# A change to a kernel

A Trainium2 kernel in raw Bass. Each change is traced through the code before it is run; then its result is given, and at the end why.

## The inputs

From the reference program:

~~~python
kernel_name = 'mk_adaln_d1_jaxref_r2_e56152'
_drawn_inputs = setup_inputs
def setup_inputs(seed: int=0):
    np.random.seed(seed)
    _w = jnp.asarray
    def _L0_attn_setup():
        import jax, jax.numpy as jnp
        import numpy as np
        EPS = 1e-12
        key = jax.random.key(seed)
        k1, k2 = jax.random.split(key)
        b, n, d = (4, 2048, 512)
        x = jax.random.normal(k1, (b, n, d), dtype=jnp.float32)
        W_qkva = jax.random.normal(k2, (3 * d, d), dtype=jnp.float32) * 0.02
        gamma = jnp.ones((d,), dtype=jnp.float32)
        return {'x': x, 'W_qkva': W_qkva, 'gamma': gamma}
    _L0_attn_in = _L0_attn_setup()
    def _L0_ffn_setup():
        import jax, jax.numpy as jnp
        import numpy as np
        BLOCK = 16
        _GRID = jnp.array([0.0, 0.5, 1.0, 1.5, 2.0, 3.0, 4.0, 6.0], dtype=jnp.float32)
        _MID = jnp.array([0.25, 0.75, 1.25, 1.75, 2.5, 3.5, 5.0], dtype=jnp.float32)
        def fp4_quant_dequant(x):
            shape = x.shape
            xb = x.reshape(shape[:-1] + (shape[-1] // BLOCK, BLOCK))
            scale = jnp.max(jnp.abs(xb), axis=-1, keepdims=True) / 6.0
            scale = jnp.maximum(scale, jnp.float32(1e-12))
            xn = xb / scale
            idx = jnp.searchsorted(_MID, jnp.abs(xn))
            q = _GRID[idx] * jnp.sign(xn) * scale
            return q.reshape(shape)
        def fp4_linear(x, w):
            xq = fp4_quant_dequant(x)
            wq = fp4_quant_dequant(w)
            return jnp.einsum('bsk,nk->bsn', xq, wq)
        key = jax.random.key(seed)
        k1, k2, k3, k4 = jax.random.split(key, 4)
        H, I = (512, 1408)
        x = jax.random.normal(k1, (4, 2048, H), dtype=jnp.float32)
        w_gate = jax.random.normal(k2, (I, H), dtype=jnp.float32) * 0.02
        w_up = jax.random.normal(k3, (I, H), dtype=jnp.float32) * 0.02
        w_down = jax.random.normal(k4, (H, I), dtype=jnp.float32) * 0.02
        return {'x': x, 'w_gate': w_gate, 'w_up': w_up, 'w_down': w_down}
    _L0_ffn_in = _L0_ffn_setup()
    _L0_c = _w((lambda *s: np.random.randn(*s).astype(np.float32) * 0.05)(2, 512))
    _L0_wmod = _w((lambda *s: np.random.randn(*s).astype(np.float32) * 0.05)(512, 6 * 512) * 512 ** (-0.5))
    _d = {'L0_attn_x': _L0_attn_in['x'], 'L0_attn_W_qkva': _L0_attn_in['W_qkva'], 'L0_attn_gamma': _L0_attn_in['gamma'], 'L0_ffn_w_gate': _L0_ffn_in['w_gate'], 'L0_ffn_w_up': _L0_ffn_in['w_up'], 'L0_ffn_w_down': _L0_ffn_in['w_down'], 'L0_c': _L0_c, 'L0_wmod': _L0_wmod}
    _x0 = _d['L0_attn_x']
    _d['L0_attn_x'] = jax.random.normal(jax.random.fold_in(jax.random.key(seed), 1), (2, 4096, 512), dtype=_x0.dtype)
    del _x0
    return _d
def setup_inputs(seed=0):
    import zlib
    import numpy as np
    out = dict(_drawn_inputs(seed))
    spreads = {'L0_attn_gamma': (1.0, 0.6)}
    factors = {'L0_ffn_w_gate': 2.689}
    for name, (base, spread) in spreads.items():
        noise = np.random.default_rng([zlib.crc32(name.encode()), seed]).standard_normal(out[name].shape)
        drawn = base * np.exp(spread * noise) if base else spread * noise
        out[name] = jnp.asarray(drawn.astype(out[name].dtype))
    for name, factor in factors.items():
        out[name] = (out[name] * factor).astype(out[name].dtype)
    return out
~~~

## The kernel

This version passes the check below. Parts that the changes do not touch are left out, as marked.

~~~python
from contextlib import ExitStack
import concourse.bass as bass
from concourse import mybir
ALU = mybir.AluOpType
ACT = mybir.ActivationFunctionType
AX = mybir.AxisListType
F32 = mybir.dt.float32
F16 = mybir.dt.float16
I32 = mybir.dt.int32
P = 128
LN_EPS = 1e-5
NORM_EPS = 1e-12
SCALE_EPS = 1e-12
BLOCK = 16
EXPONENT = 0x7F800000
HALF_BIT = 0x00400000
U_BITS = 10
X_BITS = 14
H_BITS = 12
MAGIC = 1.5 * 2.0 ** 22
Z_FACTOR = 2.0 ** 22 - 1.0
def adaln_block_kernel(nc, x, w_qkva, gamma, w_gate, w_up, w_down, c, w_mod, out):
    B, S, D = x.shape
    F = w_gate.shape[0]
    KD = D // P
    KF = F // P
    GT = 512
    NJ = GT // P
    NG = S // GT
    NT = S // P
    CH = D // P
    NQ = 3 * CH
    CHUNKS = [(s, min(GT, F - s)) for s in range(0, F, GT)]
    NC = len(CHUNKS)
    NBX, NBF = D // BLOCK, F // BLOCK
    ARENA = 24576
    assert D == GT and F % P == 0 and NC == 3 and NG % 2 == 0 and NT % 2 == 0
    x1_dram = nc.dram_tensor("x1_scratch", (B, S, D), F32, kind="Internal").ap()
    mod_dram = nc.dram_tensor("modulation_scratch", (5, B, D), F32, kind="Internal").ap()
# ... lines 40 to 43 left out
    with ExitStack() as ctx:
        def sb(name, shape, dt=F32):
            return ctx.enter_context(nc.sbuf_tensor(name, shape, dt))
        def sem(name):
            return ctx.enter_context(nc.semaphore(name))
# ... lines 49 to 58 left out
        NV = (B + 1) * KD
# ... lines 60 to 64 left out
        def col(name, n=1):
            if name not in cols:
                cols[name] = (sum(k for _, k in cols.values()), n)
            at, n = cols[name]
            assert at + n <= 56
            return small[:, at:at + n]
        arena = sb("arena", [P, ARENA])
        used = [0]
        def view(n):
            used[0] += n
            assert used[0] <= ARENA, used[0]
            return arena[:, used[0] - n:used[0]]
        bank = [ctx.enter_context(nc.psum_tensor(f"bank{n}", [P, 512], F32)) for n in range(8)]
        LEAD = 3
        def wait(eng, s, value):
            if not (isinstance(value, int) and value <= 0):
                eng.wait_ge(s, value)
# ... lines 82 to 108 left out
        uT[1] = view(KD * GT).bitcast(F16).rearrange("p (h j k t) -> p h j k t", h=2, j=NJ, k=KD)
        mixT = [view(CH * GT).rearrange("p (c t) -> p c t", c=CH) for _ in range(2)]
        xr = view(NJ * D).rearrange("p (j d) -> p j d", j=NJ)
        w_raw, w_exp = view(F), view(F)
        w_half = w_exp.bitcast(F16).rearrange("p (h n) -> p h n", h=2)
        w_s = view(NBF)
        w_r = view(NBF)
        decay = [view(GT) for _ in range(2)]
# ... lines 117 to 155 left out
        decay_ready, state_ready, mix_ready = sem("decay_ready"), sem("state_ready"), sem("mix_ready")
        mix_turned, x1_ready = sem("mix_turned"), sem("x1_ready")
        w_loaded = sem("w_loaded")
        w_amax_ready, w_s_ready, w_r_ready, w_z_ready = sem("w_amax_ready"), sem("w_s_ready"), sem("w_r_ready"), sem("w_z_ready")
        w_exp_ready, w_y_ready, w_t_ready, w_n_ready = sem("w_exp_ready"), sem("w_y_ready"), sem("w_t_ready"), sem("w_n_ready")
        w_sn_ready, w_dq_ready = sem("w_sn_ready"), sem("w_dq_ready")
        w_hi_ready, w_lo_ready, wT_loaded = sem("w_hi_ready"), sem("w_lo_ready"), sem("wT_loaded")
        NGA = B * NG
        q_bank, kv_bank, a_bank, t_bank = bank[0:2], bank[2:4], bank[4:6], bank[6:8]
        ROWS = ((1, one_ca, 1.0), (0, sa, 0.0), (4, one_cb, 1.0), (3, sbb, 0.0), (5, gb, 0.0))
        NROW, NMIX = len(ROWS), 2
        def mod_row(part):
            return wmod[0:B, part, 0, :]
        def keep_row(eng, n, kept):
            eng.dma_start(mod_dram[n], mod_row(ROWS[n][0])).then_inc(kept, 16)
        def spread_row(eng, n, loaded):
            eng.dma_start(ROWS[n][1][:, :, :], mod_dram[n].unsqueeze(0).broadcast_to([P, B, D])).then_inc(loaded, 16)
        assert KF == (B - 1) * NG + LEAD and CH == NG - LEAD - 1
        W_TURNS = 4
        W_TIMES = (-1, 0, 0, 2, 2)
        W_LATE = {0: (2, 3, 3, 3, 3), 1: (1, 2, 2, 3, 3), 2: (0, 1, 1, 2, 2)}
# ... lines 177 to 182 left out
        def w_width(kind):
            return 2 * D if kind == "gate, up" else F
        used[0] = KD * 6 * D
        xn_in = [view(D) for _ in range(2)]
        xn = [view(D) for _ in range(2)]
        y_x, e_x = view(D), view(D)
        x_half = [view(D).bitcast(F16).rearrange("p (h d) -> p h d", h=2) for _ in range(2)]
        xT = [view(D).bitcast(F16).rearrange("p (h k t) -> p h k t", h=2, k=KD) for _ in range(2)]
        s_x = [view(NBX) for _ in range(2)]
# ... lines 192 to 194 left out
        r_h, sn_h = view(NBF), [view(NBF) for _ in range(2)]
# ... lines 196 to 202 left out
        h_half = [view(F).bitcast(F16).rearrange("p (h d) -> p h d", h=2) for _ in range(2)]
        hT = [view(F).bitcast(F16).rearrange("p (h k t) -> p h k t", h=2, k=KF) for _ in range(2)]
        used[0] = 4 * NJ * D
        y_h, e_h = view(F), view(F)
        BN, MEAN, VAR, RSTD, MR, SMAX, TWO_P, PH, DSC, HK = (slice(0, 6), slice(6, 7), slice(7, 8), slice(8, 9),
                                                         slice(9, 10), slice(10, 11), slice(11, 12), slice(12, 13),
                                                         slice(13, 14), slice(14, 15))
        NTA = B * NT
# ... lines 211 to 216 left out
        f_bn_ready, f_mv_ready, f_var_ready = sem("f_bn_ready"), sem("f_mv_ready"), sem("f_var_ready")
        f_rstd_ready, f_mr_ready, f_shift_ready = sem("f_rstd_ready"), sem("f_mr_ready"), sem("f_shift_ready")
        f_xhat_ready, f_cb_ready, f_adaln_ready = sem("f_xhat_ready"), sem("f_cb_ready"), sem("f_adaln_ready")
        xq_amax_ready, xq_scale_ready, xq_recip_ready = sem("xq_amax_ready"), sem("xq_scale_ready"), sem("xq_recip_ready")
        xq_z_ready, xq_y_ready, xq_exponent_ready = sem("xq_z_ready"), sem("xq_y_ready"), sem("xq_exponent_ready")
        xq_sum_ready, xq_grid_ready, xq_minus_scale_ready = sem("xq_sum_ready"), sem("xq_grid_ready"), sem("xq_minus_scale_ready")
        xq_ready, x_hi_ready, x_lo_ready = sem("xq_ready"), sem("x_hi_ready"), sem("x_lo_ready")
        gate_ready, up_ready, silu_gate_ready = sem("gate_ready"), sem("up_ready"), sem("silu_gate_ready")
        hidden_ready, hq_amax_ready, hq_scale_ready = sem("hidden_ready"), sem("hq_amax_ready"), sem("hq_scale_ready")
        hq_recip_ready, hq_largest_ready, hq_two_over_p_ready = sem("hq_recip_ready"), sem("hq_largest_ready"), sem("hq_two_over_p_ready")
        hq_p_ready, hq_z_ready, hq_y_ready = sem("hq_p_ready"), sem("hq_z_ready"), sem("hq_y_ready")
        hq_exponent_ready, hq_sum_ready, hq_grid_ready = sem("hq_exponent_ready"), sem("hq_sum_ready"), sem("hq_grid_ready")
        hq_factor_ready, hq_minus_scale_ready, hq_ready = sem("hq_factor_ready"), sem("hq_minus_scale_ready"), sem("hq_ready")
        down_scale_ready, h_hi_ready, h_lo_ready = sem("down_scale_ready"), sem("h_hi_ready"), sem("h_lo_ready")
        down_ready, gated_ready, x2_ready = sem("down_ready"), sem("gated_ready"), sem("x2_ready")
        with nc.Block() as block:
# ... lines 233 to 261 left out
                def load_maximum(raw, src, w):
                    sp.dma_start(raw.rearrange("p (n k) -> p n k", k=src.shape[1]),
                                 src.rearrange("(n p) k -> p n k", p=P)).then_inc(raw_loaded[w], 16)
# ... lines 265 to 276 left out
                def group(i, p, b, first, last, kind):
                    if b == B - 1 and last:
                        sp.wait_ge(ssq_ready, NJ * NGA)
                        for t in range(2):
                            sp.dma_start(xn_in[t], x1_tile[t]).then_inc(x_in_loaded[t], 16)
                    if kind:
                        wait(sp, w_lo_ready, i)
                        if kind == "gate, up":
                            sp.dma_start(w_raw[:, 0:D], w_gate_tile[i]).then_inc(w_loaded, 16)
                            sp.dma_start(w_raw[:, D:2 * D], w_up_tile[i]).then_inc(w_loaded, 16)
                        else:
                            sp.dma_start(w_raw[:, 0:D], w_down_tile[i - KF][:, 0:D]).then_inc(w_loaded, 16)
                            sp.dma_start(w_raw[:, D:F], w_down_tile[i - KF][:, D:F]).then_inc(w_loaded, 16)
                    if not (isinstance(i, int) and i + 2 >= NGA):
                        sp.wait_ge(ssq_ready, NJ * (i + 1))
                        sp.dma_start(xs[p], x_group[i + 2]).then_inc(xs_loaded[p], 16)
                    if not (b == 0 and first):
                        sp.wait_ge(x1_ready, NJ * i)
                        sp.dma_start(x1_group[i - 1], xr).then_inc(x1_stored, 16)
                        sp.wait_ge(x1_stored, 16 * i)
                    sp.dma_start(xr, x_group[i]).then_inc(xr_loaded, 16)
                    if not (b == B - 1 and last):
                        turn_u(i + 1, 1 - p)
                    if kind:
                        sp.wait_ge(w_lo_ready, i + 1)
                        sp.nop(nofuse=True)
                        for src, dst in w_turns(i, kind):
                            sp.dma_start(dst, src, transpose=True).then_inc(wT_loaded, 16)
# ... lines 305 to 318 left out
                def load_residual(i, p):
                    wait(sp, x2_ready, i - 1)
                    sp.dma_start(x_res[p], x1_tile[i]).then_inc(x_res_loaded[p], 16)
                def store(i, p):
                    sp.wait_ge(x2_ready, i + 1)
                    sp.dma_start(out_tile[i], gated[p]).then_inc(out_stored[p], 16)
# ... lines 325 to 357 left out
            def _(pool):
# ... lines 359 to 409 left out
                def group(i, p, b, first, last, kind):
                    start = b == 0 and first
                    if not (b == B - 1 and last):
                        adaln(i + 1, 1 - p, b + last)
                    if start:
                        pool.wait_ge(wmax_ready, 4)
                        pool.partition_all_reduce(col("w_max", 4), col("w_part", 4), P,
                                                  bass.bass_isa.ReduceOp.max).then_inc(wmax_all, 1)
                        pool.wait_ge(wk_ready, 1)
                    if kind:
                        w_scales(i, kind)
                        w_dequantise(i, kind)
# ... lines 422 to 432 left out
                def ffn_adaln(i, p, b):
                    pool.wait_ge(f_xhat_ready, i + 1)
                    pool.tensor_tensor(xn[p], xn[p], one_cb[:, b, :], ALU.mult).then_inc(f_cb_ready, 1)
                    pool.wait_ge(f_cb_ready, i + 1)
                    pool.tensor_tensor(xn[p], xn[p], sbb[:, b, :], ALU.add).then_inc(f_adaln_ready, 1)
                def xq(i, p, b):
# ... lines 439 to 441 left out
                    pool.wait_ge(xq_minus_scale_ready, i + 1)
                    pool.wait_ge(xq_grid_ready, i + 1)
                    pool.tensor_tensor(xn[p].rearrange("p (b k) -> p b k", k=BLOCK),
                                       e_x.rearrange("p (b k) -> p b k", k=BLOCK),
                                       sn_x[p].unsqueeze(2).broadcast_to([P, NBX, BLOCK]), ALU.mult).then_inc(xq_ready, 1)
                def h_scales(i, p):
                    pool.wait_ge(hq_two_over_p_ready, i + 1)
                    wait(pool, hq_ready, i - 1)
                    pool.tensor_tensor(fst[:, p, HK], fst[:, p, TWO_P], h_minus[:, 0:1], ALU.mult).then_inc(hq_factor_ready, 1)
                    pool.wait_ge(hq_factor_ready, i + 1)
                    pool.tensor_tensor(sn_h[p], s_h[p], fst[:, p, HK].broadcast_to([P, NBF]),
                                       ALU.mult).then_inc(hq_minus_scale_ready, 1)
                    pool.wait_ge(hq_p_ready, i + 1)
                    wait(pool, gated_ready, i - 1)
                    pool.tensor_tensor(fst[:, p, DSC], fst[:, p, PH], col("down_scale"), ALU.mult).then_inc(down_scale_ready, 1)
                def ffn_add_x(i, p):
                    pool.wait_ge(gated_ready, i + 1)
                    wait(pool, x_res_loaded[p], 8 * (i - p) + 16)
                    pool.tensor_tensor(gated[p], gated[p], x_res[p], ALU.add).then_inc(x2_ready, 1)
# ... lines 461 to 481 left out
            def _(act):
# ... lines 483 to 492 left out
                def squares(i, p):
                    for j in range(NJ):
                        act.wait_ge(h_ready, NJ * i + j + 1)
                        act.activation(xs[p][:, j, :], u[:, j, :], ACT.Square,
                                       accum_out=ssq[:, p, j:j + 1]).then_inc(ssq_ready, 1)
                def u_hi(i, p):
                    act.wait_ge(rnorm_ready, i + 1)
                    wait(act, uT_loaded[1 - p], 8 * (i + p))
                    for j in range(NJ):
                        act.activation(u_half[:, 0, j, :], u[:, j, :], ACT.Copy,
                                       scale=rnorm[:, p, j:j + 1]).then_inc(u_hi_ready, 1)
                def decays(i, m):
                    act.wait_ge(a_ready, CH * i + m + 1)
                    wait(act, state_ready, CH * i + m - 1)
                    act.activation(decay[m % 2], a_bank[m % 2][:, :], ACT.Sigmoid,
                                   scale=col("qkva_scale")).then_inc(decay_ready, 1)
                def w_y(i, kind):
                    act.wait_ge(w_exp_ready, i + 1)
                    n = w_width(kind)
                    act.activation(w_raw[:, 0:n], w_raw[:, 0:n], ACT.Copy, scale=2.0 ** -22).then_inc(w_y_ready, 1)
                def w_hi(i, kind):
                    act.wait_ge(w_dq_ready, i + 1)
                    n = w_width(kind)
                    act.activation(w_half[:, 0, 0:n], w_raw[:, 0:n], ACT.Copy).then_inc(w_hi_ready, 1)
                act.wait_ge(gamma_scaled, 1)
                for n in range(KD * 3):
# ... lines 519 to 526 left out
                def ffn_apply(i, p):
                    act.wait_ge(f_shift_ready, i + 1)
                    wait(act, x_in_loaded[p], 8 * (i - p) + 16)
                    wait(act, x_lo_ready, i - 1)
                    act.activation(xn[p], xn_in[p], ACT.Identity, scale=fst[:, p, RSTD],
                                   bias=fst[:, p, MR]).then_inc(f_xhat_ready, 1)
                def y_of_x(i, p):
                    act.wait_ge(xq_z_ready, i + 1)
                    wait(act, xq_grid_ready, i)
                    act.activation(y_x, xn[p], ACT.Copy, scale=2.0 ** -22).then_inc(xq_y_ready, 1)
                def x_hi(i, p):
                    act.wait_ge(xq_ready, i + 1)
                    wait(act, xT_loaded[p], 8 * (i - p))
                    act.activation(x_half[p][:, 0, :], xn[p], ACT.Copy).then_inc(x_hi_ready, 1)
                def silu(i, p, b, n):
                    at, w = CHUNKS[n]
                    act.wait_ge(gate_ready, NC * i + n + 1)
                    if n == 0:
                        wait(act, h_lo_ready, i - 1)
                    act.activation(h[p][:, at:at + w], g_bank[n][:, 0:w], ACT.Silu,
                                   scale=col("gate_scale", B)[:, b:b + 1]).then_inc(silu_gate_ready, 1)
                def h_hi(i, p):
                    act.wait_ge(hq_ready, i + 1)
                    wait(act, hT_loaded[p], 8 * (i - p))
                    act.activation(h_half[p][:, 0, :], h[p], ACT.Copy).then_inc(h_hi_ready, 1)
                def y_of_h(i, p):
                    act.wait_ge(hq_z_ready, i + 1)
                    wait(act, hq_grid_ready, i)
                    act.activation(y_h, h[p], ACT.Copy, scale=2.0 ** -22).then_inc(hq_y_ready, 1)
                def group(i, p, b, first, last, kind):
                    more = not (b == B - 1 and last)
                    y_at, hi_at = W_LATE.get(i, W_TIMES)[1::2] if isinstance(i, int) else W_TIMES[1::2]
                    def weights(at):
                        if kind and at == y_at:
                            w_y(i, kind)
                        if kind and at == hi_at:
                            w_hi(i, kind)
                    decays(i, 0)
                    if more:
                        apply(i + 1, 1 - p)
                    else:
                        ffn_apply(0, 0)
                        ffn_apply(1, 1)
                    weights(0)
                    if more:
                        squares(i + 1, 1 - p)
                    decays(i, 1)
                    if more:
                        u_hi(i + 1, 1 - p)
                    else:
                        y_of_x(0, 0)
                    weights(1)
                    decays(i, 2)
                    weights(2)
                    if not more:
                        x_hi(0, 0)
                        y_of_x(1, 1)
                    decays(i, 3)
                    weights(3)
                act.wait_ge(ffn_rows_kept, 16 * (NROW - NMIX))
# ... lines 587 to 589 left out
                def tile(i, p, b, first, last, b2, b3):
# ... lines 591 to 593 left out
                        h_hi(i - 1, 1 - p)
                    silu(i, p, b, 1)
                    silu(i, p, b, 2)
                    y_of_h(i, p)
                    if b2 is not None:
                        y_of_x(i + 2, p)
                    if not (b == B - 1 and last):
                        silu(i + 1, 1 - p, b + last, 0)
                    if b3 is not None:
# ... lines 603 to 651 left out
                def product_a(i, p, m):
                    if m == 0:
                        wait(pe, uT_loaded[p], 8 * (i - p) + 16)
                    wait(pe, mix_ready, CH * i + m - 1)
                    product(i, p, m, 2, a_bank, a_ready)
                def product_kv(i, p, m):
                    product(i, p, m, 1, kv_bank, kv_ready)
                def product_q(i, p, m):
                    product(i, p, m, 0, q_bank, q_ready)
# ... lines 661 to 669 left out
                def group(i, p, b, first, last, kind):
                    product_a(i, p, 0)
                    product_kv(i, p, 0)
                    product_q(i, p, 0)
                    if not (b == 0 and first):
                        turn_mix(i - 1, 1 - p, (0, 1))
                    product_a(i, p, 1)
                    product_kv(i, p, 1)
                    if not (b == 0 and first):
                        turn_mix(i - 1, 1 - p, (2, 3))
                    product_q(i, p, 1)
                    for m in range(2, CH):
                        product_a(i, p, m)
                        product_kv(i, p, m)
                        product_q(i, p, m)
# ... lines 685 to 729 left out
            def _(dve):
                step = [0]
                def then(ins):
                    step[0] += 1
                    ins.then_inc(setup_step, 1)
                    dve.wait_ge(setup_step, step[0])
                def stats(i, p):
                    wait(dve, xs_loaded[p], 8 * (i - p) + 16)
                    wait(dve, shift_ready, i - 1)
                    for j in range(NJ):
                        dve.bn_stats(bn[:, p, j, :], xs[p][:, j, :]).then_inc(bn_ready, 1)
                def mean_var(i, p):
                    for j in range(NJ):
                        dve.bn_aggr(mv[:, p, j, :], bn[:, p, j, :]).then_inc(mv_ready, 1)
# ... lines 744 to 796 left out
                def weight_max(w, raw):
                    dve.wait_ge(raw_loaded[min(w, 2)], 16 if w < 2 else 32)
                    dve.tensor_reduce(col("w_part", 4)[:, w:w + 1], raw, AX.X, ALU.max,
                                      apply_absolute_value=True).then_inc(wmax_ready, 1)
# ... lines 801 to 851 left out
                def w_blocks(n):
                    return w_raw[:, 0:n].rearrange("p (b k) -> p b k", k=BLOCK)
                def w_normalise(i, kind):
# ... lines 855 to 861 left out
                    dve.tensor_scalar(w_s[:, 0:nb], w_s[:, 0:nb], 1.0 / 6.0, SCALE_EPS, ALU.mult,
                                      ALU.max).then_inc(w_s_ready, 1)
                    dve.wait_ge(w_s_ready, i + 1)
                    dve.reciprocal(w_r[:, 0:nb], w_s[:, 0:nb]).then_inc(w_r_ready, 1)
                    dve.wait_ge(w_r_ready, i + 1)
                    dve.scalar_tensor_tensor(w_blocks(n), w_blocks(n), Z_FACTOR,
                                             w_r[:, 0:nb].unsqueeze(2).broadcast_to([P, nb, BLOCK]),
                                             ALU.mult, ALU.mult).then_inc(w_z_ready, 1)
                    dve.wait_ge(w_z_ready, i + 1)
                    wait(dve, wT_loaded, 16 * W_TURNS * i)
                    dve.tensor_scalar(w_exp[:, 0:n].bitcast(I32), w_raw[:, 0:n].bitcast(I32), EXPONENT, HALF_BIT,
                                      ALU.bitwise_and, ALU.bitwise_or).then_inc(w_exp_ready, 1)
                def w_round(i, kind):
                    n = w_width(kind)
                    dve.wait_ge(w_y_ready, i + 1)
                    dve.scalar_tensor_tensor(w_raw[:, 0:n], w_exp[:, 0:n], MAGIC, w_raw[:, 0:n], ALU.max,
                                             ALU.add).then_inc(w_t_ready, 1)
                    dve.wait_ge(w_t_ready, i + 1)
                    dve.scalar_tensor_tensor(w_raw[:, 0:n], w_exp[:, 0:n], MAGIC, w_raw[:, 0:n], ALU.max,
                                             ALU.subtract).then_inc(w_n_ready, 1)
                def w_lo(i, kind):
                    dve.wait_ge(w_hi_ready, i + 1)
                    n = w_width(kind)
                    dve.tensor_tensor(w_half[:, 1, 0:n], w_raw[:, 0:n], w_half[:, 0, 0:n], ALU.subtract).then_inc(w_lo_ready, 1)
                def ffn_stats(i, p):
                    st = fst[:, p, :]
                    wait(dve, x_in_loaded[p], 8 * (i - p) + 16)
                    wait(dve, f_xhat_ready, i - 1)
                    dve.bn_stats(st[:, BN], xn_in[p]).then_inc(f_bn_ready, 1)
                def ffn_mean_var(i, p):
                    dve.bn_aggr(fst[:, p, 6:8], fst[:, p, BN]).then_inc(f_mv_ready, 1)
                def blocks(t):
                    return t.rearrange("p (b k) -> p b k", k=BLOCK)
# ... lines 895 to 899 left out
                def x_scale(i, p):
                    dve.wait_ge(xq_amax_ready, i + 1)
                    dve.tensor_scalar(s_x[p], s_x[p], 1.0 / 6.0, SCALE_EPS, ALU.mult, ALU.max).then_inc(xq_scale_ready, 1)
                def x_recip(i, p):
                    dve.wait_ge(xq_scale_ready, i + 1)
                    dve.reciprocal(r_x, s_x[p]).then_inc(xq_recip_ready, 1)
                def x_z(i, p):
                    dve.wait_ge(xq_recip_ready, i + 1)
                    dve.scalar_tensor_tensor(blocks(xn[p]), blocks(xn[p]), Z_FACTOR,
                                             r_x.unsqueeze(2).broadcast_to([P, NBX, BLOCK]),
                                             ALU.mult, ALU.mult).then_inc(xq_z_ready, 1)
                def x_exponent(i, p):
                    dve.wait_ge(xq_z_ready, i + 1)
                    wait(dve, xq_ready, i)
                    dve.tensor_scalar(e_x.bitcast(I32), xn[p].bitcast(I32), EXPONENT, HALF_BIT,
                                      ALU.bitwise_and, ALU.bitwise_or).then_inc(xq_exponent_ready, 1)
                def x_magic(i, p):
                    dve.wait_ge(xq_exponent_ready, i + 1)
                    dve.wait_ge(xq_y_ready, i + 1)
                    dve.scalar_tensor_tensor(y_x, e_x, MAGIC, y_x, ALU.max, ALU.add).then_inc(xq_sum_ready, 1)
                def x_round(i, p):
                    dve.wait_ge(xq_sum_ready, i + 1)
                    dve.scalar_tensor_tensor(e_x, e_x, MAGIC, y_x, ALU.max, ALU.subtract).then_inc(xq_grid_ready, 1)
                def quantise_x(i, p):
                    for step in (x_max, x_scale, x_recip, x_z, x_exponent, x_magic, x_round):
                        step(i, p)
                def x_lo(i, p):
                    dve.wait_ge(x_hi_ready, i + 1)
                    dve.tensor_tensor(x_half[p][:, 1, :], xn[p], x_half[p][:, 0, :], ALU.subtract).then_inc(x_lo_ready, 1)
                def hidden(i, p, b, n):
                    at, w = CHUNKS[n]
                    dve.wait_ge(silu_gate_ready, NC * i + n + 1)
                    dve.wait_ge(up_ready, NC * i + n + 1)
                    dve.scalar_tensor_tensor(h[p][:, at:at + w], up_bank[n][:, 0:w], col("up_scale", B)[:, b:b + 1],
                                             h[p][:, at:at + w], ALU.mult, ALU.mult).then_inc(hidden_ready, 1)
# ... lines 935 to 939 left out
                def h_scale(i, p):
                    dve.wait_ge(hq_amax_ready, i + 1)
                    dve.tensor_scalar(s_h[p], s_h[p], 1.0 / 6.0, SCALE_EPS, ALU.mult, ALU.max).then_inc(hq_scale_ready, 1)
                def h_largest(i, p):
                    dve.wait_ge(hq_scale_ready, i + 1)
                    wait(dve, down_scale_ready, i - 1)
                    dve.tensor_reduce(fst[:, p, SMAX], s_h[p], AX.X, ALU.max).then_inc(hq_largest_ready, 1)
                def h_recip(i, p):
                    dve.wait_ge(hq_scale_ready, i + 1)
                    dve.reciprocal(r_h, s_h[p]).then_inc(hq_recip_ready, 1)
                def h_power(i, p):
                    st = fst[:, p, :]
                    dve.wait_ge(hq_largest_ready, i + 1)
                    dve.tensor_scalar(st[:, TWO_P].bitcast(I32), st[:, SMAX].bitcast(I32), EXPONENT, EXPONENT,
                                      ALU.bitwise_and, ALU.bitwise_xor).then_inc(hq_two_over_p_ready, 1)
                    dve.tensor_scalar(st[:, PH].bitcast(I32), st[:, SMAX].bitcast(I32), EXPONENT, None,
                                      ALU.bitwise_and).then_inc(hq_p_ready, 1)
                def h_z(i, p):
                    dve.wait_ge(hq_recip_ready, i + 1)
                    dve.scalar_tensor_tensor(blocks(h[p]), blocks(h[p]), Z_FACTOR,
                                             r_h.unsqueeze(2).broadcast_to([P, NBF, BLOCK]),
                                             ALU.mult, ALU.mult).then_inc(hq_z_ready, 1)
                def h_exponent(i, p):
                    dve.wait_ge(hq_z_ready, i + 1)
                    dve.tensor_scalar(e_h.bitcast(I32), h[p].bitcast(I32), EXPONENT, HALF_BIT,
                                      ALU.bitwise_and, ALU.bitwise_or).then_inc(hq_exponent_ready, 1)
                def h_magic(i, p):
                    dve.wait_ge(hq_exponent_ready, i + 1)
                    dve.wait_ge(hq_y_ready, i + 1)
                    dve.scalar_tensor_tensor(y_h, e_h, MAGIC, y_h, ALU.max, ALU.add).then_inc(hq_sum_ready, 1)
                def h_round(i, p):
                    dve.wait_ge(hq_sum_ready, i + 1)
                    dve.scalar_tensor_tensor(e_h, e_h, MAGIC, y_h, ALU.max, ALU.subtract).then_inc(hq_grid_ready, 1)
                def h_quantised(i, p):
                    dve.wait_ge(hq_grid_ready, i + 1)
                    dve.wait_ge(hq_minus_scale_ready, i + 1)
                    dve.tensor_tensor(blocks(h[p]), blocks(e_h), sn_h[p].unsqueeze(2).broadcast_to([P, NBF, BLOCK]),
                                      ALU.mult).then_inc(hq_ready, 1)
                def h_lo(i, p):
                    dve.wait_ge(h_hi_ready, i + 1)
                    dve.tensor_tensor(h_half[p][:, 1, :], h[p], h_half[p][:, 0, :], ALU.subtract).then_inc(h_lo_ready, 1)
                def gate_out(i, p, b):
                    dve.wait_ge(down_ready, i + 1)
# ... lines 983 to 986 left out
                def first_stats(i):
                    ffn_stats(i, i % 2)
                    dve.wait_ge(f_bn_ready, i + 1)
                    ffn_mean_var(i, i % 2)
                def group(i, p, b, first, last, kind):
                    more, start = not (b == B - 1 and last), b == 0 and first
                    two_more = not (isinstance(i, int) and i + 2 >= NGA)
                    times = W_LATE.get(i, W_TIMES) if isinstance(i, int) else W_TIMES
                    def weights(at):
                        for step, when in ((w_normalise, times[0]), (w_round, times[2]), (w_lo, times[4])):
                            if kind and at == when:
                                step(i, kind)
                    weights(-1)
                    mix(i, p, b, 0, first)
                    if start:
                        weight_max(0, raw_gate)
                    else:
                        add_x(i - 1, (0, 1))
                    if not more:
                        first_stats(0)
                        first_stats(1)
                        finish_modulation()
                    weights(0)
                    if not start:
                        add_x(i - 1, (2, 3))
                    mix(i, p, b, 1, first)
                    if start:
                        weight_max(1, raw_up)
                    if more:
                        u_lo(i + 1, 1 - p)
                    else:
                        quantise_x(0, 0)
                        first_stats(2)
                    weights(1)
                    if start:
                        weight_max(2, raw_down[0])
                        weight_max(3, raw_down[1])
                    mix(i, p, b, 2, first)
                    if start:
                        weight_scales()
                    weights(2)
                    if not more:
                        x_lo(0, 0)
                        quantise_x(1, 1)
                    if two_more:
                        stats(i + 2, p)
                    mix(i, p, b, 3, first)
                    if two_more:
                        mean_var(i + 2, p)
                    weights(3)
# ... lines 1037 to 1039 left out
                def tile(i, p, b, first, last, b2, b3):
# ... lines 1041 to 1050 left out
                    def x_step(step):
                        if b2 is not None:
                            step(i + 2, p)
# ... lines 1054 to 1057 left out
                    h_recip(i, p)
                    x_step(x_recip)
                    h_largest(i, p)
                    x_step(x_z)
                    h_power(i, p)
                    h_z(i, p)
                    x_step(x_exponent)
                    if b3 is not None:
                        ffn_stats(i + 3, 1 - p)
                    h_exponent(i, p)
                    x_step(x_magic)
                    h_magic(i, p)
                    if b3 is not None:
                        ffn_mean_var(i + 3, 1 - p)
                    x_step(x_round)
                    if not (b == B - 1 and last):
                        hidden(i + 1, 1 - p, b + last, 0)
                    h_round(i, p)
# ... lines 1076 to 1081 left out
_INS = ['L0_attn_x', 'L0_attn_W_qkva', 'L0_attn_gamma', 'L0_ffn_w_gate', 'L0_ffn_w_up', 'L0_ffn_w_down', 'L0_c',
        'L0_wmod']
_OUTS = [((2, 4096, 512), 'float32')]
def kernel(**inputs):
# ... lines 1086 to 1091 left out
    for name in _INS:
        a = _np.ascontiguousarray(inputs[name])
        arrays[f"in_{name}_dram"] = a
        args.append(nc.dram_tensor(f"in_{name}_dram", a.shape, _mybir.dt.from_np(a.dtype), kind="ExternalInput").ap())
    for i, (shape, dtype) in enumerate(_OUTS):
        dt = _mybir.dt.from_np(_np.dtype(dtype))
        args.append(nc.dram_tensor(f"out_{i}_dram", shape, dt, kind="ExternalOutput").ap())
# ... lines 1099 to 1103 left out
~~~

## The check

Each version is built for the chip and then run in the instruction-level simulator with its race detector on. The run must end, and the outputs must be finite and agree with the reference within bounds. A version can fail by a data race, a semaphore race, a deadlock, NaN or inf, wrong values, a read of memory that it has not written, or a refusal by the build. The simulator fills memory that was never written with NaN and refuses most reads of bytes that still belong to an earlier tile.

## Change 1, to the kernel above

~~~diff
--- before.py
+++ after.py
@@ -6,6 +6,7 @@
 AX = mybir.AxisListType
 F32 = mybir.dt.float32
 F16 = mybir.dt.float16
+BF16 = mybir.dt.bfloat16
 I32 = mybir.dt.int32
 P = 128
 LN_EPS = 1e-5
@@ -13,12 +14,12 @@
 SCALE_EPS = 1e-12
 BLOCK = 16
 EXPONENT = 0x7F800000
-HALF_BIT = 0x00400000
 U_BITS = 10
 X_BITS = 14
 H_BITS = 12
 MAGIC = 1.5 * 2.0 ** 22
-Z_FACTOR = 2.0 ** 22 - 1.0
+UNDER_ONE = 1.0 - 2.0 ** -22
+TO_STEP = 2.0 ** 22
 def adaln_block_kernel(nc, x, w_qkva, gamma, w_gate, w_up, w_down, c, w_mod, out):
     B, S, D = x.shape
     F = w_gate.shape[0]
@@ -109,8 +110,9 @@
         uT[1] = view(KD * GT).bitcast(F16).rearrange("p (h j k t) -> p h j k t", h=2, j=NJ, k=KD)
         mixT = [view(CH * GT).rearrange("p (c t) -> p c t", c=CH) for _ in range(2)]
         xr = view(NJ * D).rearrange("p (j d) -> p j d", j=NJ)
-        w_raw, w_exp = view(F), view(F)
-        w_half = w_exp.bitcast(F16).rearrange("p (h n) -> p h n", h=2)
+        w_raw, w_pair = view(F), view(F)
+        w_half = w_pair.bitcast(F16).rearrange("p (h n) -> p h n", h=2)
+        w_step = w_pair.bitcast(BF16)[:, 0:F]
         w_s = view(NBF)
         w_r = view(NBF)
         decay = [view(GT) for _ in range(2)]
@@ -156,8 +158,8 @@
         decay_ready, state_ready, mix_ready = sem("decay_ready"), sem("state_ready"), sem("mix_ready")
         mix_turned, x1_ready = sem("mix_turned"), sem("x1_ready")
         w_loaded = sem("w_loaded")
-        w_amax_ready, w_s_ready, w_r_ready, w_z_ready = sem("w_amax_ready"), sem("w_s_ready"), sem("w_r_ready"), sem("w_z_ready")
-        w_exp_ready, w_y_ready, w_t_ready, w_n_ready = sem("w_exp_ready"), sem("w_y_ready"), sem("w_t_ready"), sem("w_n_ready")
+        w_amax_ready, w_s_ready, w_r_ready, w_y_ready = sem("w_amax_ready"), sem("w_s_ready"), sem("w_r_ready"), sem("w_y_ready")
+        w_step_ready, w_t_ready, w_n_ready = sem("w_step_ready"), sem("w_t_ready"), sem("w_n_ready")
         w_sn_ready, w_dq_ready = sem("w_sn_ready"), sem("w_dq_ready")
         w_hi_ready, w_lo_ready, wT_loaded = sem("w_hi_ready"), sem("w_lo_ready"), sem("wT_loaded")
         NGA = B * NG
@@ -185,7 +187,7 @@
         used[0] = KD * 6 * D
         xn_in = [view(D) for _ in range(2)]
         xn = [view(D) for _ in range(2)]
-        y_x, e_x = view(D), view(D)
+        t_x, step_x = view(D), view(D).bitcast(BF16)[:, 0:D]
         x_half = [view(D).bitcast(F16).rearrange("p (h d) -> p h d", h=2) for _ in range(2)]
         xT = [view(D).bitcast(F16).rearrange("p (h k t) -> p h k t", h=2, k=KD) for _ in range(2)]
         s_x = [view(NBX) for _ in range(2)]
@@ -203,7 +205,7 @@
         h_half = [view(F).bitcast(F16).rearrange("p (h d) -> p h d", h=2) for _ in range(2)]
         hT = [view(F).bitcast(F16).rearrange("p (h k t) -> p h k t", h=2, k=KF) for _ in range(2)]
         used[0] = 4 * NJ * D
-        y_h, e_h = view(F), view(F)
+        t_h, step_h = view(F), view(F).bitcast(BF16)[:, 0:F]
         BN, MEAN, VAR, RSTD, MR, SMAX, TWO_P, PH, DSC, HK = (slice(0, 6), slice(6, 7), slice(7, 8), slice(8, 9),
                                                          slice(9, 10), slice(10, 11), slice(11, 12), slice(12, 13),
                                                          slice(13, 14), slice(14, 15))
@@ -218,14 +220,14 @@
         f_rstd_ready, f_mr_ready, f_shift_ready = sem("f_rstd_ready"), sem("f_mr_ready"), sem("f_shift_ready")
         f_xhat_ready, f_cb_ready, f_adaln_ready = sem("f_xhat_ready"), sem("f_cb_ready"), sem("f_adaln_ready")
         xq_amax_ready, xq_scale_ready, xq_recip_ready = sem("xq_amax_ready"), sem("xq_scale_ready"), sem("xq_recip_ready")
-        xq_z_ready, xq_y_ready, xq_exponent_ready = sem("xq_z_ready"), sem("xq_y_ready"), sem("xq_exponent_ready")
+        xq_y_ready, xq_step_ready = sem("xq_y_ready"), sem("xq_step_ready")
         xq_sum_ready, xq_grid_ready, xq_minus_scale_ready = sem("xq_sum_ready"), sem("xq_grid_ready"), sem("xq_minus_scale_ready")
         xq_ready, x_hi_ready, x_lo_ready = sem("xq_ready"), sem("x_hi_ready"), sem("x_lo_ready")
         gate_ready, up_ready, silu_gate_ready = sem("gate_ready"), sem("up_ready"), sem("silu_gate_ready")
         hidden_ready, hq_amax_ready, hq_scale_ready = sem("hidden_ready"), sem("hq_amax_ready"), sem("hq_scale_ready")
         hq_recip_ready, hq_largest_ready, hq_two_over_p_ready = sem("hq_recip_ready"), sem("hq_largest_ready"), sem("hq_two_over_p_ready")
-        hq_p_ready, hq_z_ready, hq_y_ready = sem("hq_p_ready"), sem("hq_z_ready"), sem("hq_y_ready")
-        hq_exponent_ready, hq_sum_ready, hq_grid_ready = sem("hq_exponent_ready"), sem("hq_sum_ready"), sem("hq_grid_ready")
+        hq_p_ready, hq_y_ready, hq_step_ready = sem("hq_p_ready"), sem("hq_y_ready"), sem("hq_step_ready")
+        hq_sum_ready, hq_grid_ready = sem("hq_sum_ready"), sem("hq_grid_ready")
         hq_factor_ready, hq_minus_scale_ready, hq_ready = sem("hq_factor_ready"), sem("hq_minus_scale_ready"), sem("hq_ready")
         down_scale_ready, h_hi_ready, h_lo_ready = sem("down_scale_ready"), sem("h_hi_ready"), sem("h_lo_ready")
         down_ready, gated_ready, x2_ready = sem("down_ready"), sem("gated_ready"), sem("x2_ready")
@@ -442,7 +444,7 @@
                     pool.wait_ge(xq_minus_scale_ready, i + 1)
                     pool.wait_ge(xq_grid_ready, i + 1)
                     pool.tensor_tensor(xn[p].rearrange("p (b k) -> p b k", k=BLOCK),
-                                       e_x.rearrange("p (b k) -> p b k", k=BLOCK),
+                                       xn[p].rearrange("p (b k) -> p b k", k=BLOCK),
                                        sn_x[p].unsqueeze(2).broadcast_to([P, NBX, BLOCK]), ALU.mult).then_inc(xq_ready, 1)
                 def h_scales(i, p):
                     pool.wait_ge(hq_two_over_p_ready, i + 1)
@@ -506,10 +508,11 @@
                     wait(act, state_ready, CH * i + m - 1)
                     act.activation(decay[m % 2], a_bank[m % 2][:, :], ACT.Sigmoid,
                                    scale=col("qkva_scale")).then_inc(decay_ready, 1)
-                def w_y(i, kind):
-                    act.wait_ge(w_exp_ready, i + 1)
+                def w_steps(i, kind):
+                    act.wait_ge(w_y_ready, i + 1)
+                    wait(act, wT_loaded, 16 * W_TURNS * i)
                     n = w_width(kind)
-                    act.activation(w_raw[:, 0:n], w_raw[:, 0:n], ACT.Copy, scale=2.0 ** -22).then_inc(w_y_ready, 1)
+                    act.activation(w_step[:, 0:n], w_raw[:, 0:n], ACT.Abs, scale=TO_STEP).then_inc(w_step_ready, 1)
                 def w_hi(i, kind):
                     act.wait_ge(w_dq_ready, i + 1)
                     n = w_width(kind)
@@ -530,10 +533,10 @@
                     wait(act, x_lo_ready, i - 1)
                     act.activation(xn[p], xn_in[p], ACT.Identity, scale=fst[:, p, RSTD],
                                    bias=fst[:, p, MR]).then_inc(f_xhat_ready, 1)
-                def y_of_x(i, p):
-                    act.wait_ge(xq_z_ready, i + 1)
+                def steps_of_x(i, p):
+                    act.wait_ge(xq_y_ready, i + 1)
                     wait(act, xq_grid_ready, i)
-                    act.activation(y_x, xn[p], ACT.Copy, scale=2.0 ** -22).then_inc(xq_y_ready, 1)
+                    act.activation(step_x, xn[p], ACT.Abs, scale=TO_STEP).then_inc(xq_step_ready, 1)
                 def x_hi(i, p):
                     act.wait_ge(xq_ready, i + 1)
                     wait(act, xT_loaded[p], 8 * (i - p))
@@ -549,16 +552,16 @@
                     act.wait_ge(hq_ready, i + 1)
                     wait(act, hT_loaded[p], 8 * (i - p))
                     act.activation(h_half[p][:, 0, :], h[p], ACT.Copy).then_inc(h_hi_ready, 1)
-                def y_of_h(i, p):
-                    act.wait_ge(hq_z_ready, i + 1)
+                def steps_of_h(i, p):
+                    act.wait_ge(hq_y_ready, i + 1)
                     wait(act, hq_grid_ready, i)
-                    act.activation(y_h, h[p], ACT.Copy, scale=2.0 ** -22).then_inc(hq_y_ready, 1)
+                    act.activation(step_h, h[p], ACT.Abs, scale=TO_STEP).then_inc(hq_step_ready, 1)
                 def group(i, p, b, first, last, kind):
                     more = not (b == B - 1 and last)
-                    y_at, hi_at = W_LATE.get(i, W_TIMES)[1::2] if isinstance(i, int) else W_TIMES[1::2]
+                    step_at, hi_at = W_LATE.get(i, W_TIMES)[1::2] if isinstance(i, int) else W_TIMES[1::2]
                     def weights(at):
-                        if kind and at == y_at:
-                            w_y(i, kind)
+                        if kind and at == step_at:
+                            w_steps(i, kind)
                         if kind and at == hi_at:
                             w_hi(i, kind)
                     decays(i, 0)
@@ -574,13 +577,13 @@
                     if more:
                         u_hi(i + 1, 1 - p)
                     else:
-                        y_of_x(0, 0)
+                        steps_of_x(0, 0)
                     weights(1)
                     decays(i, 2)
                     weights(2)
                     if not more:
                         x_hi(0, 0)
-                        y_of_x(1, 1)
+                        steps_of_x(1, 1)
                     decays(i, 3)
                     weights(3)
                 act.wait_ge(ffn_rows_kept, 16 * (NROW - NMIX))
@@ -594,9 +597,9 @@
                         h_hi(i - 1, 1 - p)
                     silu(i, p, b, 1)
                     silu(i, p, b, 2)
-                    y_of_h(i, p)
+                    steps_of_h(i, p)
                     if b2 is not None:
-                        y_of_x(i + 2, p)
+                        steps_of_x(i + 2, p)
                     if not (b == B - 1 and last):
                         silu(i + 1, 1 - p, b + last, 0)
                     if b3 is not None:
@@ -864,20 +867,16 @@
                     dve.wait_ge(w_s_ready, i + 1)
                     dve.reciprocal(w_r[:, 0:nb], w_s[:, 0:nb]).then_inc(w_r_ready, 1)
                     dve.wait_ge(w_r_ready, i + 1)
-                    dve.scalar_tensor_tensor(w_blocks(n), w_blocks(n), Z_FACTOR,
+                    dve.scalar_tensor_tensor(w_blocks(n), w_blocks(n), UNDER_ONE,
                                              w_r[:, 0:nb].unsqueeze(2).broadcast_to([P, nb, BLOCK]),
-                                             ALU.mult, ALU.mult).then_inc(w_z_ready, 1)
-                    dve.wait_ge(w_z_ready, i + 1)
-                    wait(dve, wT_loaded, 16 * W_TURNS * i)
-                    dve.tensor_scalar(w_exp[:, 0:n].bitcast(I32), w_raw[:, 0:n].bitcast(I32), EXPONENT, HALF_BIT,
-                                      ALU.bitwise_and, ALU.bitwise_or).then_inc(w_exp_ready, 1)
+                                             ALU.mult, ALU.mult).then_inc(w_y_ready, 1)
                 def w_round(i, kind):
                     n = w_width(kind)
-                    dve.wait_ge(w_y_ready, i + 1)
-                    dve.scalar_tensor_tensor(w_raw[:, 0:n], w_exp[:, 0:n], MAGIC, w_raw[:, 0:n], ALU.max,
+                    dve.wait_ge(w_step_ready, i + 1)
+                    dve.scalar_tensor_tensor(w_raw[:, 0:n], w_step[:, 0:n], MAGIC, w_raw[:, 0:n], ALU.max,
                                              ALU.add).then_inc(w_t_ready, 1)
                     dve.wait_ge(w_t_ready, i + 1)
-                    dve.scalar_tensor_tensor(w_raw[:, 0:n], w_exp[:, 0:n], MAGIC, w_raw[:, 0:n], ALU.max,
+                    dve.scalar_tensor_tensor(w_raw[:, 0:n], w_step[:, 0:n], MAGIC, w_raw[:, 0:n], ALU.max,
                                              ALU.subtract).then_inc(w_n_ready, 1)
                 def w_lo(i, kind):
                     dve.wait_ge(w_hi_ready, i + 1)
@@ -903,25 +902,19 @@
                 def x_recip(i, p):
                     dve.wait_ge(xq_scale_ready, i + 1)
                     dve.reciprocal(r_x, s_x[p]).then_inc(xq_recip_ready, 1)
-                def x_z(i, p):
+                def x_y(i, p):
                     dve.wait_ge(xq_recip_ready, i + 1)
-                    dve.scalar_tensor_tensor(blocks(xn[p]), blocks(xn[p]), Z_FACTOR,
+                    dve.scalar_tensor_tensor(blocks(xn[p]), blocks(xn[p]), UNDER_ONE,
                                              r_x.unsqueeze(2).broadcast_to([P, NBX, BLOCK]),
-                                             ALU.mult, ALU.mult).then_inc(xq_z_ready, 1)
-                def x_exponent(i, p):
-                    dve.wait_ge(xq_z_ready, i + 1)
-                    wait(dve, xq_ready, i)
-                    dve.tensor_scalar(e_x.bitcast(I32), xn[p].bitcast(I32), EXPONENT, HALF_BIT,
-                                      ALU.bitwise_and, ALU.bitwise_or).then_inc(xq_exponent_ready, 1)
+                                             ALU.mult, ALU.mult).then_inc(xq_y_ready, 1)
                 def x_magic(i, p):
-                    dve.wait_ge(xq_exponent_ready, i + 1)
-                    dve.wait_ge(xq_y_ready, i + 1)
-                    dve.scalar_tensor_tensor(y_x, e_x, MAGIC, y_x, ALU.max, ALU.add).then_inc(xq_sum_ready, 1)
+                    dve.wait_ge(xq_step_ready, i + 1)
+                    dve.scalar_tensor_tensor(t_x, step_x, MAGIC, xn[p], ALU.max, ALU.add).then_inc(xq_sum_ready, 1)
                 def x_round(i, p):
                     dve.wait_ge(xq_sum_ready, i + 1)
-                    dve.scalar_tensor_tensor(e_x, e_x, MAGIC, y_x, ALU.max, ALU.subtract).then_inc(xq_grid_ready, 1)
+                    dve.scalar_tensor_tensor(xn[p], step_x, MAGIC, t_x, ALU.max, ALU.subtract).then_inc(xq_grid_ready, 1)
                 def quantise_x(i, p):
-                    for step in (x_max, x_scale, x_recip, x_z, x_exponent, x_magic, x_round):
+                    for step in (x_max, x_scale, x_recip, x_y, x_magic, x_round):
                         step(i, p)
                 def x_lo(i, p):
                     dve.wait_ge(x_hi_ready, i + 1)
@@ -954,26 +947,21 @@
                                       ALU.bitwise_and, ALU.bitwise_xor).then_inc(hq_two_over_p_ready, 1)
                     dve.tensor_scalar(st[:, PH].bitcast(I32), st[:, SMAX].bitcast(I32), EXPONENT, None,
                                       ALU.bitwise_and).then_inc(hq_p_ready, 1)
-                def h_z(i, p):
+                def h_y(i, p):
                     dve.wait_ge(hq_recip_ready, i + 1)
-                    dve.scalar_tensor_tensor(blocks(h[p]), blocks(h[p]), Z_FACTOR,
+                    dve.scalar_tensor_tensor(blocks(h[p]), blocks(h[p]), UNDER_ONE,
                                              r_h.unsqueeze(2).broadcast_to([P, NBF, BLOCK]),
-                                             ALU.mult, ALU.mult).then_inc(hq_z_ready, 1)
-                def h_exponent(i, p):
-                    dve.wait_ge(hq_z_ready, i + 1)
-                    dve.tensor_scalar(e_h.bitcast(I32), h[p].bitcast(I32), EXPONENT, HALF_BIT,
-                                      ALU.bitwise_and, ALU.bitwise_or).then_inc(hq_exponent_ready, 1)
+                                             ALU.mult, ALU.mult).then_inc(hq_y_ready, 1)
                 def h_magic(i, p):
-                    dve.wait_ge(hq_exponent_ready, i + 1)
-                    dve.wait_ge(hq_y_ready, i + 1)
-                    dve.scalar_tensor_tensor(y_h, e_h, MAGIC, y_h, ALU.max, ALU.add).then_inc(hq_sum_ready, 1)
+                    dve.wait_ge(hq_step_ready, i + 1)
+                    dve.scalar_tensor_tensor(t_h, step_h, MAGIC, h[p], ALU.max, ALU.add).then_inc(hq_sum_ready, 1)
                 def h_round(i, p):
                     dve.wait_ge(hq_sum_ready, i + 1)
-                    dve.scalar_tensor_tensor(e_h, e_h, MAGIC, y_h, ALU.max, ALU.subtract).then_inc(hq_grid_ready, 1)
+                    dve.scalar_tensor_tensor(h[p], step_h, MAGIC, t_h, ALU.max, ALU.subtract).then_inc(hq_grid_ready, 1)
                 def h_quantised(i, p):
                     dve.wait_ge(hq_grid_ready, i + 1)
                     dve.wait_ge(hq_minus_scale_ready, i + 1)
-                    dve.tensor_tensor(blocks(h[p]), blocks(e_h), sn_h[p].unsqueeze(2).broadcast_to([P, NBF, BLOCK]),
+                    dve.tensor_tensor(blocks(h[p]), blocks(h[p]), sn_h[p].unsqueeze(2).broadcast_to([P, NBF, BLOCK]),
                                       ALU.mult).then_inc(hq_ready, 1)
                 def h_lo(i, p):
                     dve.wait_ge(h_hi_ready, i + 1)
@@ -1058,13 +1046,11 @@
                     h_recip(i, p)
                     x_step(x_recip)
                     h_largest(i, p)
-                    x_step(x_z)
+                    x_step(x_y)
                     h_power(i, p)
-                    h_z(i, p)
-                    x_step(x_exponent)
+                    h_y(i, p)
                     if b3 is not None:
                         ffn_stats(i + 3, 1 - p)
-                    h_exponent(i, p)
                     x_step(x_magic)
                     h_magic(i, p)
                     if b3 is not None:
~~~

### Trace

1. Diff in order.
 - Constants: `HALF_BIT` and `Z_FACTOR` go; `BF16`, `UNDER_ONE`, `TO_STEP` come.
 - Views: `w_pair` replaces `w_exp`, with `w_half` and the bf16 `w_step` on it. `t_x`/`step_x` and `t_h`/`step_h` replace `y_x`/`e_x` and `y_h`/`e_h`.
 - Semaphores: the z and exponent ones go; the `*_step_ready` ones come.
 - Pool: `xq` reads `xn[p]` in place.
 - ScalarE: `w_steps`, `steps_of_x`, `steps_of_h` write |y|·2^22 with `ACT.Abs`; `w_steps` gains the `wT_loaded` wait.
 - VectorE: y replaces z; the exponent steps go, with their waits on `wT_loaded` and `xq_ready`. Magic and round read the bf16 step; round writes `xn[p]` or `h[p]`.
 - `quantise_x` and the `tile` order drop the exponent steps.

2. Is the scaled value the same? Before, z = x·(2^22 − 1)·r, then y = z·2^-22. Now y = x·(1 − 2^-22)·r. The constants differ by exactly 2^22 and 1 − 2^-22 fits fp32, so y has the same bits apart from subnormals. A tie such as 2.5 still lands just below it.

3. Does a bf16 |y|·2^22 give the right rounding step? Before, C was 1.5·2^k or `MAGIC`.
 - |y| < 1.5: `MAGIC` = 1.5·2^22 wins, spacing 0.5, as before.
 - |y| = 1.7: C lies in [2^22, 2^23), spacing 0.5. A bf16 there is a multiple of 2^15, so C + y loses only bits of y. Largest C is 2^23 − 2^15 and adding 2 does not cross.
 - y = 1.999: C rounds to 2^23, spacing 1 above, t = C + 2, grid 2, correct. y = −1.999: t falls below 2^23, spacing 0.5, gives −2, correct.
 - y = −2.004: C = 2^23, t lies below with spacing 0.5, gives −2, correct. Larger |y| moves C by at least 2^16, so t stays above.
 - y = 3.99 or −4.01: C = 2^24, both give magnitude 4.
 - y = 5 − tiny: C is about 5·2^22, spacing 2, choices 4 and 6, picks 4, as `_MID` asks.
 The final C − t is exact and negative of the grid, matching the minus scale. Zero gives zero. Values hold.

4. Are the new operands legal? `view(D).bitcast(BF16)[:, 0:D]` is 512 bf16, 1024 of 2048 bytes in SBUF. ScalarE reads fp32 and writes bf16 to SBUF. The Trainium skill's ScalarE page lists abs among the functions present in every table set, so no new set is needed. VectorE takes bf16 in0 with fp32 in1, converting to fp32 inside. No integer bitcast remains on the step. Arena totals are unchanged.

5. Weight path. `w_half[:, 0]` and `w_step` share the first half of `w_pair`. Can ScalarE overwrite halves still being transposed? `w_steps(i)` waits `wT_loaded` ≥ 64·i: at i = 0 nothing, at i = 1 64, at i = 14 896. SP issues four transposes per i at 16 each, so 64·i is all of 0..i−1. Transposes of i follow `w_lo_ready` i + 1, which descends from `w_steps(i)`, so no later increment can fill the count. `w_lo` writes `w_half[:, 1]` after `w_step_ready`, inheriting that wait.

6. Does `w_hi(i)` overwrite `w_step` before `w_round` has read it? `w_hi` waits `w_dq_ready`, which Pool raises in `w_dequantise`, lines left out. That product needs the second round's result in `w_raw`, and its code is untouched; before, `w_hi` overwrote `w_exp` under the same order. In `w_raw`, ScalarE reads after `w_y_ready`; VectorE rewrites only after `w_step_ready`, then after `w_t_ready`. That order is printed.

7. Could the moved wait deadlock? In group i ScalarE blocks on transposes of i−1. SP issues them in group i−1 after `turn_u(i)` and `w_lo_ready` i. The halves that `turn_u(i)` needs come from `u_hi`/`u_lo` in group i−1, and `w_lo(i−1)` is also there, at slot 2 (slot 3 for 0 and 1). All lie earlier in every queue. `W_LATE` keeps normalise before steps before round: 0,1,1 for i = 2. No cycle.

8. x path. `steps_of_x(i)` waits `xq_y_ready` i + 1 and `xq_grid_ready` i, so both readers of `step_x` for i−1 are complete. `x_magic(i)` writes `t_x` after `xq_step_ready` i + 1, which descends from `xq_grid_ready` i, so `x_round(i−1)` has finished reading. `x_round` writes `xn[p]` after `xq_sum_ready`; ScalarE's read of it ended before `xq_step_ready`. Pool reads `xn[p]` after `xq_grid_ready`. Trips 0, 1 and a middle one follow the same counts.

9. The lost `wait(dve, xq_ready, i)`: what else leaned on it? It guarded `e_x` against Pool, which no longer reads that buffer. It also held `x_max(i)`, writing `s_x[p]`, behind Pool's use of `s_x[p]` for i−2. `x_max` is left out, but it needs the `xn[p]` of tile i: `ffn_adaln(i)` waits `f_xhat_ready`, `ffn_apply(i)` waits `x_lo_ready` i−1, `x_lo(i−2)` waits `x_hi_ready`, and that waits `xq_ready` i−1. `xq(i−2)` waited `xq_minus_scale_ready` first. For i = 2 the chain reaches `xq(0)`. The data path itself restores the order. `r_x` stays on VectorE, with `x_recip(i)` behind `x_z`'s successor through `xq_step_ready` of i−1.

10. h path. `steps_of_h(i)` waits `hq_grid_ready` i; `h_magic` waits `hq_step_ready`; `h_round` waits `hq_sum_ready`; `h_quantised` waits `hq_grid_ready` and works in place on matching elements. `t_h` of i−1 is released through `hq_grid_ready` i as in step 8. The removed `h_exponent` held only the wait on z, now taken by ScalarE.

11. First writes over old arena tenants: the second view changes writer from VectorE to ScalarE, the first the other way. ScalarE's first write follows `xq_y_ready` ≥ 1 (or `hq_y_ready` ≥ 1), so it knows all VectorE waited for before its old write. VectorE's `t_x` write follows ScalarE's step. The old tenants of `t_x` and `step_x` are left out, but neither writer knows less.

12. Tile order: ScalarE runs `steps_of_h(i)` then `steps_of_x(i + 2)`; VectorE issues both `x_y(i + 2)` and `h_y(i)` before `x_magic`. In group 15, `quantise_x(0, 0)` waits for `steps_of_x(0, 0)`, after `decays(15, 1)`, as before; `x_lo(0, 0)` precedes `quantise_x(1, 1)`, matching `x_hi(0, 0)` before `steps_of_x(1, 1)`. No circle.

13. Weighing: no fault found. The riskiest new access is ScalarE's `w_step` write over `w_half`, closed by `wait(act, wT_loaded, 16 * W_TURNS * i)`; next is the dropped `xq_ready` wait, closed by the `x_lo_ready` chain. The forecast is a pass, with slight doubt left for unseen lines.

Verdict before the run: it passes the check (chance of passing: 91 in 100).

### Result

The version failed with a data race.

~~~text
RaceCondition: Single-core race (core 0)
READ(arena) without proper synchronization with prior op WRITE(arena) which is DVE instruction #579, but this READ is only synchronized with DVE instructions through #578.
Prior Instruction I-9330 : DVE BNStats wait:S[f_xhat_ready]>=2 out=[dt.float32@arena_set+17584:[[24576, 128], [1, 6]]] in=[dt.float32@arena_set+12800:[[24576, 128], [1, 512]]]  update:S[f_bn_ready]++1
Current Instruction I-9335 : DVE BNStatsAggregate out=[dt.float32@arena_set+17590:[[24576, 128], [1, 2]]] in=[dt.float32@arena_set+17584:[[24576, 128], [1, 6]]]  update:S[f_mv_ready]++1
  F
~~~

## Trying a fix

`BNStats` waits `f_xhat_ready` >= 2, so it is `ffn_stats(3, 1)`, issued by `tile(0)` as VectorE #579. It writes `BN`, which `BNStatsAggregate`, the read in `ffn_mean_var(3, 1)`, takes. VectorE is synchronized only through #578, by issue order `h_y(0)`. Before the change, `h_exponent(0)` came after `ffn_stats(3, 1)`, and `h_magic(0)` waited for its `hq_exponent_ready`, which also covered the statistics. The change removed `h_exponent`; now `h_magic` waits `hq_step_ready`, whose chain starts at `h_y`, issued before the statistics. `xq_sum_ready` is waited for only later, in `x_round`. A repair can make VectorE wait for `f_bn_ready` of tile i + 3, count i + 4, before the aggregation. `first_stats` already has such a wait; only the `tile` call lacks one.

~~~diff
--- before.py
+++ after.py
@@ -1055,4 +1055,5 @@
                     h_magic(i, p)
                     if b3 is not None:
+                        dve.wait_ge(f_bn_ready, i + 4)
                         ffn_mean_var(i + 3, 1 - p)
                     x_step(x_round)
~~~

`ffn_stats` raises `f_bn_ready` once per tile, so i + 4 counts tiles 0 to i + 3 and orders the write of `BN` before its read. The increment comes from an instruction already issued, so the wait adds no cycle. The other printed reads of `xn[p]`, `h[p]`, `t_x`, `t_h` and both step views have waits of their own. What remains is a left-out VectorE line that leaned on a removed exponent wait; that risk is modest. Chance of passing: 88 in 100.

The patched version passed the check.

The run confirms the cause and shows no second fault; the patched version was not run on a chip. `dve.wait_ge(f_bn_ready, i + 4)` cures the fault for the check and orders exactly the write of `BN` before its read, keeping all of change 1. It gives up freedom to start the aggregation before the statistics complete. Moving the wait out of `first_stats` into `ffn_mean_var`, as `i + 1`, would serve both callers; that was not run.

## Why change 1 failed

The message supplies the rule: on VectorE a same-engine read needs proper synchronization with the write. Before the change, the increment of `h_exponent` gave that order. The Trainium skill's VectorE page measures stale same-engine reads, but says that one intervening Vector op removes them. Two stand here, `x_magic` and `h_magic`, so a chip is likely unharmed. That was measured on other ops, not on `bn_stats`.

On a chip. Only the checker objects to this; by the code and the pages no harm to the result on a chip follows (not run).

The trace in hindsight. Step 10 went wrong: "The removed `h_exponent` held only the wait on z". It also raised `hq_exponent_ready` from behind `ffn_stats`, and `h_magic` waited on it. Step 12 listed the tile order but passed over `ffn_stats` and `ffn_mean_var`, whose neighbours had changed. The printed `ffn_mean_var` contains no wait, while `first_stats` puts `dve.wait_ge(f_bn_ready, i + 1)` between the same two calls. That contrast shows that `tile` relied on a borrowed wait; the patched version gives it its own. Step 13's "no fault found" falls with step 10.

Step 11 claims too much for `step_h`. The old write of `h_exponent(0)` also came after the wait of `ffn_stats(3, 1)` on `x_in_loaded[1]`, and `hq_y_ready` ≥ 1 does not carry that to ScalarE. The patched version passed, so the check found no fault there.

Step 3 has an arithmetic slip. For y = 3.99, 3.99·64 = 255.36, so C is 255·2^16 and not 2^24. The spacing is 1 and the result is still 4.

To carry over. When an instruction and its semaphore are removed from an engine's stream, check every later access, also one beyond the next wait, that was ordered behind an earlier access only through that increment. Each needs another order, by a wait or an explicit drain, that covers the earlier access. Here the wait of `h_magic`, on `hq_step_ready`, reached back only to `h_y`, which was issued before the statistics.
